# A change to a kernel

A Trainium2 kernel in raw Bass. Each change is traced through the code before it is run; then its result is given, and at the end why.

## The inputs

From the reference program:

~~~python
kernel_name = 'mk_adj_preln_d2_adj_r2_aa3cb6'
~~~

The reference program's inputs, by name, type and shape:

~~~text
x: float32 [128, 128, 128]
adj: float32 [128, 128]
L0_gnn_W1: float32 [128, 128]
L0_gnn_b1: float32 [128]
L0_gnn_W2: float32 [128, 128]
L0_gnn_b2: float32 [128]
L1_gnn_Wg0: float32 [128, 128]
L1_gnn_bg0: float32 [128]
L1_gnn_Wg1: float32 [128, 128]
L1_gnn_bg1: float32 [128]
L1_gnn_Wih: float32 [4, 512, 128]
L1_gnn_Whh: float32 [4, 512, 128]
L1_gnn_bih: float32 [4, 512]
L1_gnn_bhh: float32 [4, 512]
~~~

## The kernel

This version passes the check below. Parts that the changes do not touch are left out, as marked.

~~~python
from contextlib import ExitStack
import concourse.bass as bass
from concourse import mybir
F32 = mybir.dt.float32
ALU = mybir.AluOpType
ACT = mybir.ActivationFunctionType
AX_X = mybir.AxisListType.X
N = 128
F = 16
LEAF = 16
LEVELS = 4
SPLITS = [[64], [32, 96], [16, 48, 80, 112]]
LANES = 2 * LEVELS
QR_SWEEPS = 16
DEFLATE = 8.0 * 2.0 ** -24
QR_EPS2 = (2.0 ** -24) ** 2
# ... lines 17 to 22 stand in the diff
STREAMS = 4
ROUNDS = BATCH // (GB * STREAMS)
GW = GB * D
SKIPS = 4
# ... lines 27 to 33 left out
class Tally:
    def __init__(self, sem, base=0):
        self.sem, self.base, self.n = sem, base, 0
# ... lines 37 to 40 left out
    def last(self, eng):
        eng.wait_ge(self.sem, self.base + self.n)
def build(nc, t_in, out):
    with ExitStack() as ctx:
        def sb(name, shape, dt=F32):
            return ctx.enter_context(nc.sbuf_tensor(name, shape, dt))
        def sem(name):
            return ctx.enter_context(nc.semaphore(name))
        banks = [ctx.enter_context(nc.psum_tensor(f"bank{i}", [128, 512], F32)) for i in range(8)]
        adj = sb("adj", [N, N])
        ident = sb("ident", [N, N + 1])
        ones = sb("ones", [N, N])
        below = sb("below", [N, N + 1])
        iota_f = sb("iota_f", [N, N])
        iota_p = sb("iota_p", [N, 1])
# ... lines 56 to 64 stand in the diff
        hB = sb("hB", [N, N])
        eB = sb("eB", [N, N])
        dB = sb("dB", [N, N])
        m = [sb(f"m{i}", [N, N]) for i in range(10)]
        PV = sb("PV", [N, 8 * GW])
        RC = sb("RC", [N, N * LANES])
        BIG = sb("BIG", [N, 8 * GW])
# ... lines 72 to 75 left out
        U = sb("U", [N, N])
# ... lines 77 to 85 left out
        X = sb("X", [N, BATCH, D])
# ... lines 87 to 93 left out
        bias = sb("bias", [N, 4 * SKIPS])
# ... lines 95 to 101 left out
        x_in = [sem(f"x_in{c}") for c in range(X_CHUNKS)]
        tables = sem("tables")
        weights_in = sem("weights_in")
# ... lines 105 to 111 stand in the diff
        ln_dev = sem("ln_dev")
        ln_done = sem("ln_done")
        eig_done = sem("eig_done")
        def per_stream(name):
            return [sem(f"{name}{i}") for i in range(STREAMS)]
        hid_ready, relu_ready = map(per_stream, ("hid", "relu"))
        out_ready, out_kept, back_ready, x1_ready = map(per_stream, ("o", "ok", "back", "x1"))
        h1_ready, mix_ready, mix_kept, lin_ready, lin_kept = map(per_stream, ("h1", "mix", "mixk", "lin", "link"))
        y_ready, z_ready, z_kept, conv_ready, H_ready = map(per_stream, ("y", "z", "zk", "conv", "H"))
        gates_ready, acts_ready, cell_part, cell_ready = map(per_stream, ("gates", "acts", "cellp", "cell"))
        tanh_ready, hidden_ready, turned_ready, sum_ready = map(per_stream, ("tanh", "hidden", "turned", "sum"))
# ... lines 123 to 130 left out
        consts = sem("consts")
        v_ = sem("v_")
        hv = sem("hv")
# ... lines 134 to 148 stand in the diff
        from_pe = sem("from_pe")
        rs_in = sem("rs_in")
        rs_out = sem("rs_out")
        st1, st2, tw = sem("st1"), sem("st2"), sem("tw")
        pool_s = sem("pool_s")
        pool_q = sem("pool_q")
        stv = sem("stv")
        q_in = sem("q_in")
        q_pe = sem("q_pe")
        q_act = sem("q_act")
# ... lines 159 to 175 stand in the diff
        d16, e16 = leaf[LP, 0:16], leaf[LP, 16:32]
        am = leaf[LP, 32:48]
        tmp = leaf[LP, 48:64]
        oh = leaf[LP, 64:80]
        runs = [leaf2[LP, 0:32], leaf2[LP, 32:64]]
        pick = leaf2[LP, 64:112].rearrange("p (c f) -> p c f", f=LEAF)
        sg = leaf[LP, 96:160]
        y16, span2, span4, span8, gam, neg16, prod, ratio, gain = (leaf3[LP, c * LEAF:(c + 1) * LEAF] for c in range(9))
        pair = leaf3[LP, 17 * LEAF:19 * LEAF].rearrange("p (b r c) -> p b r c", r=2, c=2)
        odd = leaf3[LP, 19 * LEAF:19 * LEAF + 8]
        four = leaf3[LP, 19 * LEAF + 8:19 * LEAF + 12].rearrange("p (r c) -> p r c", c=2)
        det, fresh, length, shrink, lift = (leaf3[LP, 11 * LEAF + c * (LEAF + 1):11 * LEAF + (c + 1) * (LEAF + 1)]
# ... lines 188 to 196 left out
        hT = [BIG[:, (6 + c) * GW:(7 + c) * GW] for c in range(2)]
        ring = [spare[:, (8 + c) * GW:(9 + c) * GW] for c in range(RING)]
        Q1, QH, QA, QU, QI, QV = (ahead[:, c * N:(c + 1) * N] for c in range(6))
# ... lines 200 to 222 left out
        def window(v, p, j, w0, nw):
            first = w0 * p + j
            return nodes(v)[:, first:first + (nw - 1) * p + 1:p, :]
        bank = [[banks[2 * i + c % 2][:] for c in range(4)] for i in range(STREAMS)]
# ... lines 227 to 234 left out
        def _(sp):
# ... lines 236 to 244 left out
            for t, name in ((b2B, "L0_gnn_b2"), (bg0B, "L1_gnn_bg0"), (bg1B, "L1_gnn_bg1")):
                sp.dma_start(t[:], t_in[name].rearrange("(a d) -> a d", a=1).to_broadcast([N, D])).then_inc(weights_in, 16)
# ... lines 247 to 260 left out
        def _(pool):
            p = Tally(consts)
            nc.gpsimd.memset(ones[:], 1.0).then_inc(pool_s, 1)
            pool.wait_ge(pool_s, 1)
            p.did(nc.gpsimd.affine_select(out=ident[:, 0:N], in_=ones[:], compare_op=ALU.is_equal, fill=0.0,
                                          base=0, pattern=[[-1, N]], channel_multiplier=1))
            p.did(nc.gpsimd.affine_select(out=below[:, 0:N], in_=ones[:], compare_op=ALU.is_gt, fill=0.0,
# ... lines 268 to 272 left out
            p.did(nc.gpsimd.iota(grid[:], pattern=[[1, F]], base=0, channel_multiplier=F,
                                 allow_small_or_imprecise_dtypes=True))
            p.did(nc.gpsimd.memset(leaf2[:], 1.0))
# ... lines 276 to 281 stand in the diff
            q = Tally(pool_q)
            def op(ins):
                q.did(ins)
                q.last(pool)
            op(nc.gpsimd.memset(S(NEG1, 2), -1.0))
            op(nc.gpsimd.memset(S(HALF, 2), 0.5))
            op(nc.gpsimd.memset(leaf3[LP, :], 1.0))
# ... lines 289 to 291 left out
            def go(ins):
                return q.did(ins)
# ... lines 294 to 402 left out
            nc.gpsimd.tensor_tensor(L(LFB), L(LF), L(LF + 1), ALU.subtract).then_inc(rs_out, 1)
# ... lines 404 to 406 left out
            nc.gpsimd.tensor_tensor(ln[:, 2, FIRST:BATCH], ln[:, 1, FIRST:BATCH],
                                    half[:].to_broadcast([N, BATCH - FIRST]), ALU.pow).then_inc(last_dev, 1)
        @block.scalar
        def _(act):
            act.wait_ge(rs_in, 1)
            nc.scalar.activation(sc[:, 6:7], sc[:, 4:5], ACT.Sqrt).then_inc(rs_out, 1)
            def x_statistics(b):
                total, lower, at = ln[:, 0, b:b + 1], ln[:, 3, b:b + 1], X[:, b, :]
                if b % (BATCH // X_CHUNKS) == 0:
                    act.wait_ge(x_in[b // (BATCH // X_CHUNKS)], 16)
                nc.scalar.activation(QP[0], at, ACT.Copy, accum_out=total).then_inc(stats_done, 1)
                act.wait_ge(stats_done, 3 * b + 1)
                nc.scalar.activation(lower, total, ACT.Copy, scale=-1.0 / D).then_inc(stats_done, 1)
# ... lines 420 to 439 stand in the diff
            nc.scalar.activation(ln[:, 2, :], ln[:, 1, :], ACT.Sqrt).then_inc(ln_dev, 1)
            copy = ACT.Copy
            act.wait_ge(q_pe, 1)
            nc.scalar.activation(QA, banks[3][:, 0:N], copy).then_inc(q_act, 1)
            act.wait_ge(q_pe, 2)
            nc.scalar.activation(QI, banks[6][:, 0:N], copy).then_inc(q_act, 1)
            act.wait_ge(q_pe, 3)
            nc.scalar.activation(QU, banks[4][:, 0:N], copy).then_inc(q_act, 1)
            act.wait_ge(q_pe, 4)
            nc.scalar.activation(h_neg[:], banks[5][:, 0:1], copy, scale=-1.0).then_inc(q_act, 1)
            for e in range(1, DOUBLINGS + 2):
                if e <= DOUBLINGS:
                    act.wait_ge(q_pe, squares_done(e))
# ... lines 453 to 455 left out
                if e > 1:
                    act.wait_ge(q_pe, sum_done(e - 1))
                    nc.scalar.activation(QI, banks[6][:, 0:N], copy).then_inc(q_act, 1)
            act.wait_ge(q_pe, sum_done(DOUBLINGS) + 1)
            act.wait_ge(q_act, 4)
            nc.scalar.activation(QV, banks[3][:, 0:N], copy, scale=h_neg[:]).then_inc(q_act, 1)
            act.wait_ge(q_pe, sum_done(DOUBLINGS) + 2)
            nc.scalar.activation(QT[:], banks[4][:, 0:N], copy).then_inc(q_act, 1)
            for c in range(2 * SKIPS):
                act.wait_ge(w_turned, c + 1)
                nc.scalar.activation(wT[:, c // SKIPS, c % SKIPS, :], banks[c % 2][:], ACT.Copy).then_inc(w_kept, 1)
            act.wait_ge(ln_done, 1)
            scale = sc[:, SCALE:SCALE + 1]
            nc.scalar.activation(pair_step[:, 1:, 1, 1, 0:LEVELS], EV[:, :, 1:N - 2:2].rearrange("p l b -> p b l"),
                                 ACT.Square, scale=scale).then_inc(ln_dev, 1)
            nc.scalar.activation(pair_step[:, 1:, 1, 1, LEVELS:LANES],
                                 EV[:, :, ::-1][:, :, 2:N:2].rearrange("p l b -> p b l"),
                                 ACT.Square, scale=scale).then_inc(ln_dev, 1)
            nc.scalar.activation(inner[:, :, 0:LEVELS], EV[:, :, 0:N:2].rearrange("p l b -> p b l"),
                                 ACT.Square, scale=scale).then_inc(ln_dev, 1)
            nc.scalar.activation(inner[:, :, LEVELS:LANES], EV[:, :, ::-1][:, :, 1:N:2].rearrange("p l b -> p b l"),
                                 ACT.Square, scale=scale).then_inc(ln_dev, 1)
            act.wait_ge(small_turned, 1)
            nc.scalar.activation(adjT[:], banks[0][:, 0:N], ACT.Copy).then_inc(w_kept, 1)
            nc.scalar.activation(bias[:], banks[0][:, N:N + 4 * SKIPS], ACT.Copy).then_inc(w_kept, 1)
            act.wait_ge(small_turned, 2)
            nc.scalar.activation(G0[:], banks[1][:, 0:N], ACT.Copy).then_inc(w_kept, 1)
            act.wait_ge(ln_done, 1)
            def turn_norm(g):
                for b in range(GB):
                    at = slice(g * GB + b, g * GB + b + 1)
                    ins = nc.scalar.activation(hs[g % STREAMS][:, b * D:(b + 1) * D], X[:, g * GB + b, :],
                                               ACT.Relu, bias=ln[:, 3, at], scale=ln[:, 2, at])
# ... lines 489 to 495 stand in the diff
                                     ACT.Copy).then_inc(first_kept, 1)
            for g in range(GROUPS + 2):
                if g < GROUPS:
# ... lines 499 to 504 left out
            nc.scalar.activation(sc[:, 24:28], sc[:, 20:24], ACT.Sqrt).then_inc(rs_out, 1)
            def batch(it, i, b):
                return it * (STREAMS * GB) + (i * GB + b)
            def normalize(it, i, b, done):
                at = bass.ds(batch(it, i, b), 1)
# ... lines 510 to 513 left out
            for it in range(ROUNDS):
                for i in range(STREAMS):
                    act.wait_ge(hid_ready[i], it + 1)
                    nc.scalar.activation(linS[i], bank[i][3 * it % 2], ACT.Relu, bias=b1[:, 0:1]).then_inc(relu_ready[i], 1)
                if it == ROUNDS - 2:
                    act.wait_ge(ln_var, 2)
                    nc.scalar.activation(ln[:, 2, 0:FIRST], ln[:, 1, 0:FIRST], ACT.Sqrt).then_inc(ln_dev, 1)
# ... lines 521 to 525 left out
            def gates(it, c, i, qs):
                p, j, _, nw = CELLS[c]
                T = GB * nw
                for q in qs:
                    if q == GATE_F and j == 0:
                        continue
                    at = (p - 1) * 4 + q
                    last = nc.scalar.activation(gate_out[q][i][:, 0:T], gate(i, q, T),
                                                ACT.Tanh if q == GATE_G else ACT.Sigmoid, bias=bias[:, at:at + 1])
                if q == GATE_F:
                    last.then_inc(acts_ready[i], 1)
            def cell_tanh(it, c, i):
                T = GB * CELLS[c][3]
# ... lines 539 to 567 left out
        B = [b[:, 0:N] for b in banks]
        M = [x[:] for x in m]
        @block.tensor
        def _(pe):
            n = [0]
            def mms(*jobs):
                n[0] += 1
                pe.wait_ge(to_pe, n[0])
                for j in jobs:
                    if len(j) == 2:
                        last = nc.tensor.transpose(j[0], j[1], ident[:, 0:N])
                    else:
                        last = nc.tensor.matmul(j[0], j[1], j[2], start=True, stop=True)
                last.then_inc(from_pe, 1)
            def keep_clock(n, spot):
# ... lines 583 to 602 stand in the diff
            pe.wait_ge(consts, 8)
            nc.tensor.matmul(banks[3][:, 0:1], adj[:], ones[:, 0:1], start=True, stop=True).then_inc(from_pe, 1)
            keep_clock(8, B[5])
            mms((B[4], ones[:], M[4]))
# ... lines 607 to 624 stand in the diff
                pe.wait_ge(q_act, powers_kept(e - 1) if e > 1 else 3)
                if e < DOUBLINGS:
                    nc.tensor.matmul(B[3], low, up, start=True, stop=True)
                if e <= DOUBLINGS:
                    nc.tensor.matmul(B[4], up, low, start=True, stop=True).then_inc(q_pe, 1)
                if e > 1:
                    pe.wait_ge(q_act, sum_kept(e - 2))
                    nc.tensor.matmul(B[6], low, QI, start=True, stop=False)
                    nc.tensor.matmul(B[6], ident[:, 0:N], QI, start=False, stop=True).then_inc(q_pe, 1)
            pe.wait_ge(q_act, sum_kept(DOUBLINGS))
            nc.tensor.matmul(B[3], QI, QU, start=True, stop=True).then_inc(q_pe, 1)
            pe.wait_ge(q_act, sum_kept(DOUBLINGS) + 1)
            nc.tensor.matmul(B[4], QU, QV, start=True, stop=False)
            nc.tensor.matmul(B[4], ident[:, 0:N], ident[:, 0:N], start=False, stop=True).then_inc(q_pe, 1)
            pe.wait_ge(weights_in, 16 * (2 * SKIPS + 10))
            for c in range(2 * SKIPS):
                if c >= 2:
                    pe.wait_ge(w_kept, c - 1)
                for q in range(4):
                    last = nc.tensor.transpose(banks[c % 2][:, q * D:(q + 1) * D], w_nat[:, c // SKIPS, c % SKIPS, q, :],
                                               ident[:, 0:N])
                last.then_inc(w_turned, 1)
            pe.wait_ge(w_kept, 2 * SKIPS)
            nc.tensor.transpose(banks[0][:, 0:N], adj[:], ident[:, 0:N])
            K = 4 * SKIPS
            nc.tensor.matmul(banks[0][:, N:N + K], bias_nat[:, 0, :], ident[0:K, 0:K], start=True, stop=False)
            nc.tensor.matmul(banks[0][:, N:N + K], bias_nat[:, 1, :], ident[0:K, 0:K],
                             start=False, stop=True).then_inc(small_turned, 1)
            pe.wait_ge(w_kept, 2 * SKIPS + 2)
            nc.tensor.matmul(banks[1][:, 0:N], bg0B[:], adjT[:], start=True, stop=True).then_inc(small_turned, 1)
# ... lines 655 to 667 stand in the diff
                    last = nc.tensor.matmul(banks[4 + g % 2][:, b * D:(b + 1) * D], hT[g % 2][:, b * D:(b + 1) * D], W1[:],
                                            start=True, stop=True)
                last.then_inc(first_ready, 1)
            for g in range(GROUPS + 1):
                if g == 7:
                    for c in range(2):
                        pe.wait_ge(stv, c + 1)
                        ins = nc.tensor.matmul(banks[6][:, 0:1], BIG[:, c * N:(c + 1) * N], ones[:, 0:1],
# ... lines 676 to 683 left out
            pe.wait_ge(first_kept, GROUPS)
            def also(*jobs):
                for j in jobs:
                    last = nc.tensor.matmul(j[0], j[1], j[2], start=True, stop=True)
                last.then_inc(from_pe, 1)
# ... lines 689 to 709 left out
            for it in range(ROUNDS):
                for i in range(STREAMS):
                    g = it * STREAMS + i
                    for b in range(GB):
                        last = nc.tensor.matmul(bank[i][3 * it % 2][:, b * N:(b + 1) * N], X[:, g * GB + b, :], U[:],
                                                start=True, stop=True)
                    last.then_inc(hid_ready[i], 1)
                for i in range(STREAMS):
# ... lines 718 to 720 left out
                    for b in range(GB):
                        last = nc.tensor.matmul(bank[i][(3 * it + 1) % 2][:, b * D:(b + 1) * D],
                                                linS[i][:, b * N:(b + 1) * N], W2[:], start=True, stop=True)
                    last.then_inc(out_ready[i], 1)
# ... lines 725 to 729 left out
            def mix(it, i, later):
# ... lines 731 to 733 left out
                for b in range(GB):
                    last = nc.tensor.matmul(bank[i][0][:, b * N:(b + 1) * N], hs[i][:, b * D:(b + 1) * D], adjT[:],
                                            start=True, stop=True)
                last.then_inc(mix_ready[i], 1)
            def turn_back(it, i):
                pe.wait_ge(hidden_ready[i], it * len(CELLS) + len(CELLS))
                for b in range(GB):
                    last = nc.tensor.transpose(bank[i][1][:, b * D:(b + 1) * D], nodes(HS[i])[:, :, b],
                                               ident[:, 0:N])
                last.then_inc(turned_ready[i], 1)
# ... lines 744 to 746 left out
            def zed(it, i):
                pe.wait_ge(y_ready[i], it + 1)
                for b in range(GB):
                    last = nc.tensor.matmul(bank[i][3][:, b * D:(b + 1) * D], yS[i][:, b * N:(b + 1) * N], Wg1[:],
                                            start=True, stop=True)
                last.then_inc(z_ready[i], 1)
            def conv(it, i):
                pe.wait_ge(z_kept[i], it + 1)
                for b in range(GB):
                    last = nc.tensor.matmul(bank[i][0][:, b * N:(b + 1) * N], zS[i][:, b * D:(b + 1) * D], adjT[:],
                                            start=True, stop=True)
                last.then_inc(conv_ready[i], 1)
            def cell(it, c, i):
                p, j, w0, nw = CELLS[c]
                T = GB * nw
# ... lines 762 to 770 left out
                for q in early:
                    last = nc.tensor.matmul(gate(i, q, T), wT[:, 0, p - 1, q * D:(q + 1) * D], xt,
                                            start=True, stop=(j == 0))
                if j:
                    pe.wait_ge(hidden_ready[i], it * len(CELLS) + c)
                    for q in early:
                        last = nc.tensor.matmul(gate(i, q, T), wT[:, 1, p - 1, q * D:(q + 1) * D],
                                                hS[i][:, 0:T], start=False, stop=True)
                for q in todo:
                    if q in early:
                        continue
                    last = nc.tensor.matmul(gate(i, q, T), wT[:, 0, p - 1, q * D:(q + 1) * D], xt,
                                            start=True, stop=(j == 0))
                    if j:
                        last = nc.tensor.matmul(gate(i, q, T), wT[:, 1, p - 1, q * D:(q + 1) * D],
                                                hS[i][:, 0:T], start=False, stop=True)
                last.then_inc(gates_ready[i], 1)
# ... lines 788 to 807 left out
        def _(dve):
# ... lines 809 to 811 left out
            def op(ins):
                t.did(ins)
                t.last(dve)
            def ask(ins):
                ins.then_inc(to_pe, 1)
                asked[0] += 1
                answered[0] += 1
                dve.wait_ge(from_pe, answered[0])
            def S(i, n=1):
                return sc[:, i:i + n]
            def total(dst, a, b, alu=ALU.add, junk=None):
                op(V.tensor_tensor_reduce(out=(m[9][:] if junk is None else junk), in0=a, in1=b, scale=1.0, scalar=0.0,
# ... lines 824 to 832 stand in the diff
            op(V.tensor_reduce(S(1), adj[:], AX_X, ALU.add))
            total(S(2), adj[:], I)
            op(V.tensor_tensor(S(3), S(1), S(2), ALU.subtract))
# ... lines 836 to 839 left out
            V.tensor_scalar(S(4), S(3), TINY, None, ALU.max).then_inc(rs_in, 1)
            t.did(V.scalar_tensor_tensor(out=M[5], in0=I, scalar=S(3), in1=adj[:], op0=ALU.mult, op1=ALU.subtract))
            dve.wait_ge(rs_in, 1)
            dve.wait_ge(rs_out, 1)
            op(V.reciprocal(S(6), S(6)))
            op(V.tensor_tensor(S(7), S(6), S(6), ALU.mult))
            op(V.tensor_tensor(S(7), S(7), S(4), ALU.mult))
            op(V.tensor_scalar(S(7), S(7), -0.5, 1.5, ALU.mult, ALU.add))
            op(V.tensor_scalar(S(7), S(7), S(6), S(5), ALU.mult, ALU.mult))
            ask(V.tensor_scalar(M[4], I, S(7), None, ALU.mult))
# ... lines 850 to 943 stand in the diff
                ins.then_inc(to_pe, 1)
                asked[0] += 1
                answered[0] += 1
                return answered[0]
            def also():
                answered[0] += 1
                return answered[0]
            def hear(answer):
# ... lines 952 to 961 stand in the diff
                mean, var, off = ln[:, 0, r], ln[:, 1, r], ln[:, 3, r]
                op(V.tensor_tensor(mean, st[:, 1, :], st[:, 4, :], ALU.subtract))
# ... lines 964 to 968 left out
            def inverse(r):
                mean, var, inv, off = (ln[:, c, r] for c in range(4))
                op(V.reciprocal(inv, inv))
# ... lines 972 to 980 left out
            n_e = go(V.scalar_tensor_tensor(out=M[0], in0=eB[:], scalar=-1.0, in1=eB[:], op0=ALU.mult, op1=ALU.max))
            n_E = go(V.tensor_copy(EV[:], eB[:].unsqueeze(1).to_broadcast([N, LEVELS, N])))
            dve.wait_ge(v_, n_dB)
            n_D = go(V.tensor_copy(D4[:], dB[:].unsqueeze(1).to_broadcast([N, LEVELS, N])))
            dve.wait_ge(v_, n_e)
# ... lines 986 to 996 left out
            n_h = go(V.tensor_reduce(S(HI), M[4], AX_X, ALU.max))
# ... lines 998 to 1005 left out
            dve.wait_ge(v_, n_h)
            n_h = go(V.tensor_scalar(S(H1), S(HI), S(LO), 1.001 / (N * F), ALU.subtract, ALU.mult))
            dve.wait_ge(v_, n_h)
            n_sc = go(V.tensor_scalar(S(SCALE), S(H1), N * F / (8 * 1.001), 1e-12, ALU.mult, ALU.max))
            for l in range(LEVELS - 1):
# ... lines 1011 to 1013 left out
                n_s = go(V.tensor_scalar(wrow[:, l, right], eB[:, left], 0.0, -2.0, ALU.is_ge, ALU.mult))
                go(V.tensor_scalar(wrow[:, 3 + l, left], M[0][:, left], 2.0 ** 0.5, None, ALU.mult))
                go(V.tensor_scalar(wrow[:, 3 + l, right], M[0][:, left], 2.0 ** 0.5, None, ALU.mult))
                if l == 0:
                    dve.wait_ge(v_, n_h)
                    n_h = go(V.scalar_tensor_tensor(out=S(LO), in0=S(H1), scalar=-0.5, in1=S(LO),
# ... lines 1020 to 1022 left out
                dve.wait_ge(v_, n_s)
# ... lines 1024 to 1052 left out
            def sturm(sem):
                op(V.tensor_scalar(XS, XG[:], S(SCALE), None, ALU.mult))
                points = XS.unsqueeze(1).to_broadcast([N, PAIRS // 2, F])
                for half_of, one in ((UPPER, 0), (LOWER, 1)):
                    go(V.tensor_tensor(det[:, half_of, 0, :], DS2[:, half_of, 1 - one:2 - one].to_broadcast([N, PAIRS // 2, F]),
                                       points, ALU.subtract))
                    n_a = go(V.tensor_tensor(step_of[:, half_of, 1, 0, :],
                                             DS2[:, half_of, one:one + 1].to_broadcast([N, PAIRS // 2, F]),
                                             points, ALU.subtract))
                dve.wait_ge(v_, n_a)
                n_a = go(V.tensor_tensor(step_of[:, :, 0, 0, :], det[:, :, 0, :], step_of[:, :, 1, 0, :], ALU.mult))
                go(V.tensor_tensor(step_of[:, :, 0, 1, :], det[:, :, 0, :], step_of[:, :, 1, 1, :], ALU.mult))
                dve.wait_ge(v_, n_a)
# ... lines 1066 to 1127 left out
            for f in range(2, F):
                c = f % 2
                dve.wait_ge(v_, n_b[c])
                ins = V.scalar_tensor_tensor(out=below_j[c], in0=iota_f[:], scalar=cnt[:, f:f + 1], in1=below_j[c],
# ... lines 1132 to 1150 left out
            STRETCH = PAIRS // 8
# ... lines 1152 to 1163 left out
            def twisted(sem):
# ... lines 1165 to 1168 left out
                for lanes, rows in ((slice(0, LEVELS), D4[:]), (slice(LEVELS, LANES), D4[:, :, ::-1])):
                    go(V.tensor_scalar(pair_step[:, :, 1, 0, lanes], rows[:, :, 0:N:2].rearrange("p l b -> p b l"),
                                       S(SCALE), S(LAMS), ALU.mult, ALU.subtract))
                    n_s = go(V.tensor_scalar(second[:, :, lanes], rows[:, :, 1:N:2].rearrange("p l b -> p b l"),
                                             S(SCALE), S(LAMS), ALU.mult, ALU.subtract))
                dve.wait_ge(v_, n_s)
                n_s = go(V.tensor_tensor(pair_step[:, :, 0, 0, :], second, pair_step[:, :, 1, 0, :], ALU.mult))
                go(V.tensor_tensor(pair_step[:, 1:, 0, 1, :], second[:, 1:, :], pair_step[:, 1:, 1, 1, :], ALU.mult))
                dve.wait_ge(v_, n_s)
# ... lines 1178 to 1183 left out
                for b in range(1, PAIRS):
                    dve.wait_ge(sem, told)
                    before = minor[:, b - 1, :, :]
                    if b % STRETCH == 0:
                        k, live = b // STRETCH, split_at[2 * b] + 1
# ... lines 1189 to 1195 left out
                        before = entry[:, k]
# ... lines 1197 to 1214 left out
                n_e = go(V.reciprocal(over_entry, entry[:, :, 0, :]))
# ... lines 1216 to 1219 left out
                dve.wait_ge(v_, n_e)
# ... lines 1221 to 1223 left out
                n_r = go(V.tensor_tensor(ratio[:, ::STRETCH, 0, :], entry[:, :, 0, :], over[:, ::STRETCH, 1, :], ALU.mult))
# ... lines 1225 to 1418 left out
            def cell(it, c, i):
                p, j, _, nw = CELLS[c]
                T = GB * nw
# ... lines 1422 to 1430 left out
            def hidden(it, c, i):
                p, j, w0, nw = CELLS[c]
                T = GB * nw
# ... lines 1434 to 1509 left out
~~~

## The check

Each version is built for the chip and then run in the instruction-level simulator with its race detector on. The run must end, and the outputs must be finite and agree with the reference within bounds. A version can fail by a data race, a semaphore race, a deadlock, NaN or inf, wrong values, a read of memory that it has not written, or a refusal by the build. The simulator fills memory that was never written with NaN and refuses most reads of bytes that still belong to an earlier tile. The race detector takes semaphore waits and drains, with what follows from them, as order. Queue order serves between TensorE's matmuls and transposes, except in the row-tile case below; on another engine it does not order a compute instruction's write after an earlier compute instruction's read, whatever the distance. It also counts as data races, when nothing orders them, two engines on one PSUM bank and 32-partition quadrant, reads included; two matmuls from different row tiles of one tiling mode into one bank and quadrant; and two Pool instructions in which different Q7 cores both read or both write the same 16 partitions, the cores being counted from each operand's start partition. A wait on an engine's compute instruction covers its earlier compute instructions. Most reads of SBUF or PSUM bytes last written under another tensor's name are refused, padding included.

## Change 1, to the kernel above

~~~diff
--- before.py
+++ after.py
@@ -17,6 +17,8 @@
 TINY = 1e-30
 REGULAR = 1e-12
 REFINES = 3
+NUDGE = 1e-10
+FLOOR = 1e-26
 HELD = 4
 BATCH, D = 128, 128
 GB = 4
@@ -56,9 +58,13 @@
         grid = sb("grid", [N, F])
         Lap = sb("Lap", [N, N])
         A = sb("A", [N, N])
-        uB = sb("uB", [N, 2, N])
-        UC = sb("UC", [N, N, 3])
-        Um = UC[:, :, 2]
+        rowsB = sb("rowsB", [N, 3 * N])
+        Um = sb("Um", [N, N])
+        invB = sb("invB", [N, N, 2])
+        uyB = sb("uyB", [N, N])
+        ytB = sb("ytB", [N, N])
+        nudge = sb("nudge", [N, N])
+        floor = sb("floor", [N, 1])
         wB = sb("wB", [N, N])
         sc = sb("sc", [N, 64])
         h_neg = sb("h_neg", [N, 1])
@@ -105,7 +111,7 @@
         w_turned = sem("w_turned")
         w_kept = sem("w_kept")
         small_turned = sem("small_turned")
-        normed, turned_h, h_kept, first_ready, first_kept = map(sem, ("normed", "turned_h", "h_kept", "first", "firstk"))
+        normed, turned_h, hT_kept, first_ready, first_kept = map(sem, ("normed", "turned_h", "hT_kept", "first", "firstk"))
         ring_in = [sem(f"ring_in{c}") for c in range(RING)]
         last_dev = sem("last_dev")
         ln_var = sem("ln_var")
@@ -134,15 +140,15 @@
         x_ready = sem("x_ready")
         xb_ready = sem("xb_ready")
         s_ready = sem("s_ready")
-        sg_ready = sem("sg_ready")
-        row_ready = sem("row_ready")
-        pb_ready = sem("pb_ready")
+        yrow_ready = sem("yrow_ready")
+        ycol_ready = sem("ycol_ready")
+        inv_ready = sem("inv_ready")
+        h_kept = sem("h_kept")
+        taken = sem("taken")
         sigma_ready = sem("sigma_ready")
-        e_ready = sem("e_ready")
         u_ready = sem("u_ready")
         p_ready = sem("p_ready")
         a_ready = sem("a_ready")
-        acol_ready = sem("acol_ready")
         leaf_ready = sem("leaf_ready")
         leaf_sign = sem("leaf_sign")
         to_pe = sem("to_pe")
@@ -159,17 +165,24 @@
         stored = sem("stored")
         block = ctx.enter_context(nc.Block())
         STEPS = N - 1
-        ST, DEN, SGE1, SGE, K3, NHP, PT, R, ACOL = range(10, 19)
-        MU = 8
-        HUM, HU, HV, HG = range(20, 24)
+        XL, HX, T1, E1, KAPPA, V_, ACOL, YM, HN = range(10, 19)
         def two_sigma(k):
             return sc[:, 24 + k % 2:25 + k % 2]
         def sign(k):
             return sc[:, 26 + k % 2:27 + k % 2]
-        def half_x(k):
-            return sc[:, 28 + k % 2:29 + k % 2]
+        def u_row(k):
+            at = (1 + k % 2) * N
+            return rowsB[:, at:at + N]
+        def s_and_ut(k):
+            step = (1 + k % 2) * N + 1
+            return rowsB[:, k:k + step + 1:step]
+        ROW, COLUMN, Y_T, Y_COL = range(4)
+        def taken_by(k, what):
+            return 1 + 4 * k + what + 1 - (2 if k + 1 == STEPS and what == Y_T else 0)
+        alpha = invB[:, :, 0]
+        eta = invB[:, :, 1]
         def live(k):
-            return slice(k + 1, N)
+            return slice(k + 2, N)
         def S_(i):
             return sc[:, i:i + 1]
         LP = slice(0, 1)
@@ -276,6 +289,7 @@
             p.did(nc.gpsimd.memset(sg, 1.0))
             p.did(nc.gpsimd.memset(half[:], 0.5))
             pool.wait_ge(consts, 8)
+            nc.gpsimd.tensor_scalar(nudge[:], ident[:, 0:N], NUDGE, None, ALU.mult).then_inc(pool_s, 1)
             pool.wait_ge(leaf_ready, 1)
             S = lambda i, n=1: sg[:, i:i + n]
             PAR, NEG1, HALF, P_, OG = 0, 2, 4, 14, 18
@@ -420,20 +434,27 @@
                 act.wait_ge(stats_done, 3 * b + 2)
                 nc.scalar.activation(QP[1], at, ACT.Square, bias=lower,
                                      accum_out=ln[:, 1, b:b + 1]).then_inc(stats_done, 1)
+            act.wait_ge(yrow_ready, 1)
+            nc.scalar.activation(dB[:, 0:1], banks[6][:, 0:1], ACT.Copy).then_inc(taken, 1)
             for k in range(STEPS):
                 t = k + 1
                 act.wait_ge(s_ready, k + 1)
-                nc.scalar.activation(two_sigma(k), banks[7][:, 1:2], ACT.Sqrt, scale=4.0).then_inc(sigma_ready, 1)
-                nc.scalar.activation(half_x(k), banks[7][:, 0:1], ACT.Abs, scale=0.5).then_inc(sigma_ready, 1)
-                nc.scalar.activation(S_(ST), banks[7][:, 1:2], ACT.Copy, bias=TINY).then_inc(sigma_ready, 1)
-                act.wait_ge(a_ready, k + 1)
-                nc.scalar.activation(S_(ACOL), A[:, t:t + 1], ACT.Copy, scale=below[:, t:t + 1]).then_inc(acol_ready, 1)
+                nc.scalar.activation(two_sigma(k), banks[7][:, 1:2], ACT.Sqrt, bias=floor[:], scale=4.0).then_inc(sigma_ready, 1)
                 if t + 1 < N:
                     act.wait_ge(xb_ready, k + 1)
-                    nc.scalar.activation(uB[:, k % 2, t + 1:N], banks[0][:, t + 1:N], ACT.Copy).then_inc(row_ready, 1)
-                act.wait_ge(sg_ready, k + 1)
-                act.wait_ge(sigma_ready, 3 * k + 1)
-                nc.scalar.activation(eB[:, k:k + 1], sign(k), ACT.Identity, scale=two_sigma(k)).then_inc(e_ready, 1)
+                    nc.scalar.activation(u_row(k)[:, t + 1:N], banks[0][:, t + 1:N], ACT.Copy, scale=-1.0).then_inc(taken, 1)
+                    act.wait_ge(a_ready, k + 1)
+                    nc.scalar.activation(S_(ACOL), A[:, t:t + 1], ACT.Copy, scale=below[:, t:t + 1]).then_inc(taken, 1)
+                act.wait_ge(yrow_ready, k + 2)
+                nc.scalar.activation(ytB[:, t:t + 1], banks[2][:, t:t + 1], ACT.Copy).then_inc(taken, 1)
+                if t + 1 < N:
+                    act.wait_ge(ycol_ready, k + 1)
+                    nc.scalar.activation(S_(YM), banks[4][:, 0:1], ACT.Copy, scale=below[:, t:t + 1]).then_inc(taken, 1)
+                act.wait_ge(inv_ready, k + 1)
+                nc.scalar.activation(hB[:, k:k + 1], alpha[:, t:t + 1], ACT.Copy, scale=eta[:, t:t + 1]).then_inc(h_kept, 1)
+                if t + 1 < N:
+                    act.wait_ge(h_kept, 2 * k + 1)
+                    nc.scalar.activation(S_(HN), hB[:, k:k + 1], ACT.Copy, scale=eta[:, t:t + 1]).then_inc(h_kept, 1)
                 for b in range(stat_at(k), stat_at(k + 1)):
                     x_statistics(b)
             act.wait_ge(ln_var, 1)
@@ -489,7 +510,7 @@
                 ins.then_inc(normed, 1)
             def turn_keep(g):
                 act.wait_ge(turned_h, g + 1)
-                nc.scalar.activation(hT[g % 2], banks[g % 2][:], ACT.Copy).then_inc(h_kept, 1)
+                nc.scalar.activation(hT[g % 2], banks[g % 2][:], ACT.Copy).then_inc(hT_kept, 1)
             def first_keep(g):
                 act.wait_ge(first_ready, g + 1)
                 nc.scalar.activation(X[:, g * GB:(g + 1) * GB, :], batches(banks[4 + g % 2][:]),
@@ -583,20 +604,26 @@
                 for _ in range(n):
                     nc.tensor.matmul(spot, ones[:], ones[:], start=True, stop=True)
             def householder(k):
+                t = k + 1
+                from_t = slice(t, N)
+                x_c = ident[:, N:N + 1]
+                x_wide = x_c.to_broadcast([N, N])
+                idle = (1800 - 12 * (N - t)) // 512 + 1
                 pe.wait_ge(x_ready, k + 1)
-                t = k + 1
-                x_wide = ident[:, N:N + 1].to_broadcast([N, N])
-                u_c = UC[:, k, 2:3]
                 nc.tensor.matmul(banks[7][:, 0:2], x_wide, ident[:, t:N + 1:N - t], start=True, stop=True).then_inc(s_ready, 1)
                 if t + 1 < N:
                     nc.tensor.matmul(banks[0][:, t + 1:N], x_wide, ident[:, t + 1:N], start=True, stop=True).then_inc(xb_ready, 1)
                 keep_clock(1, B[5])
-                pe.wait_ge(u_ready, k + 1)
                 pe.wait_ge(a_ready, k + 1)
-                nc.tensor.matmul(banks[1][:, live(k)], u_c.to_broadcast([N, N]), A[:, live(k)],
-                                 start=True, stop=True).then_inc(pb_ready, 1)
-                nc.tensor.matmul(banks[2][:, 0:1], A[:], u_c, start=True, stop=True).then_inc(p_ready, 1)
-                keep_clock(4, B[5])
+                if k:
+                    pe.wait_ge(taken, taken_by(k - 1, Y_T))
+                nc.tensor.matmul(banks[2][:, from_t], x_wide, A[:, from_t], start=True, stop=True).then_inc(yrow_ready, 1)
+                if t + 1 < N:
+                    nc.tensor.matmul(banks[4][:, 0:1], A[:], x_c, start=True, stop=True).then_inc(ycol_ready, 1)
+                    pe.wait_ge(u_ready, k + 1)
+                    nc.tensor.matmul(banks[1][:, from_t], Um[:, k:k + 1].to_broadcast([N, N]), A[:, from_t],
+                                     start=True, stop=True).then_inc(p_ready, 1)
+                keep_clock(idle - 1, B[5])
             pe.wait_ge(pool_s, 1)
             keep_clock(3, B[5])
             pe.wait_ge(adj_in, 16)
@@ -607,18 +634,16 @@
             keep_clock(1, B[5])
             mms((B[3], M[6]))
             keep_clock(5, B[5])
-            for k in range(LEAF):
+            pe.wait_ge(a_ready, 1)
+            nc.tensor.matmul(banks[6][:, 0:1], ident[:, 0:1].to_broadcast([N, N]), A[:, 0:1], start=True, stop=True).then_inc(yrow_ready, 1)
+            for k in range(STEPS):
                 householder(k)
-            mms((B[3], ones[:], M[2]))
-            keep_clock(6, B[5])
-            for k in range(LEAF, STEPS):
-                householder(k)
-            mms((B[3], ones[:], M[2]), (B[4], Um, Um))
+            mms((B[4], Um[:], Um[:]))
             pe.wait_ge(q_in, 1)
             nc.tensor.transpose(B[3], Q1, ident[:, 0:N]).then_inc(q_pe, 1)
             nc.tensor.matmul(B[6], Q1, ident[:, 0:N], start=True, stop=False)
             nc.tensor.matmul(B[6], ident[:, 0:N], ident[:, 0:N], start=False, stop=True).then_inc(q_pe, 1)
-            nc.tensor.transpose(B[4], Um, ident[:, 0:N]).then_inc(q_pe, 1)
+            nc.tensor.transpose(B[4], Um[:], ident[:, 0:N]).then_inc(q_pe, 1)
             nc.tensor.matmul(banks[5][:, 0:1], hB[:], ident[:, 0:1], start=True, stop=True).then_inc(q_pe, 1)
             for e in range(1, DOUBLINGS + 2):
                 up, low = (QA, Q1) if e == 1 else (QP[(e - 1) % 2], QL[(e - 1) % 2])
@@ -655,13 +680,13 @@
             def turn(g):
                 pe.wait_ge(normed, g + 1)
                 if g >= 2:
-                    pe.wait_ge(h_kept, g - 1)
+                    pe.wait_ge(hT_kept, g - 1)
                 for b in range(GB):
                     last = nc.tensor.transpose(banks[g % 2][:, b * D:(b + 1) * D], hs[g % STREAMS][:, b * D:(b + 1) * D],
                                                ident[:, 0:N])
                 last.then_inc(turned_h, 1)
             def first_product(g):
-                pe.wait_ge(h_kept, g + 1)
+                pe.wait_ge(hT_kept, g + 1)
                 if g >= 2:
                     pe.wait_ge(first_kept, g - 1)
                 for b in range(GB):
@@ -824,9 +849,10 @@
                                           op0=ALU.mult, op1=alu, accum_out=dst))
             I = ident[:, 0:N]
             op(V.memset(sc[:], 0.0))
-            op(V.memset(eB[:], 0.0))
+            op(V.memset(rowsB[:], 0.0))
             op(V.memset(hB[:], 0.0))
-            op(V.memset(UC[:], 0.0))
+            op(V.memset(Um[:], 0.0))
+            op(V.memset(floor[:], FLOOR))
             op(V.memset(wrow[:], 0.0))
             dve.wait_ge(adj_in, 16)
             dve.wait_ge(consts, 8)
@@ -850,94 +876,85 @@
             ask(V.scalar_tensor_tensor(out=M[6], in0=M[5], scalar=S(7), in1=B[4], op0=ALU.mult, op1=ALU.mult))
             op(V.tensor_tensor(Lap[:], M[6], B[3], ALU.add))
             op(V.tensor_scalar(Lap[:], Lap[:], 0.5, None, ALU.mult))
-            op(V.tensor_tensor(ident[:, N:N + 1], Lap[:, 0:1], below[:, 0:1], ALU.mult))
+            dve.wait_ge(pool_s, 2)
+            V.scalar_tensor_tensor(out=ident[:, N:N + 1], in0=Lap[:, 0:1], scalar=below[:, 0:1], in1=nudge[:, 1:2],
+                                   op0=ALU.mult, op1=ALU.add).then_inc(x_ready, 1)
             V.tensor_copy(A[:], Lap[:]).then_inc(a_ready, 1)
-            V.tensor_copy(sc[:, 40:41], sc[:, 1:2]).then_inc(x_ready, 1)
-            op(V.tensor_copy(UC[:, 0:N - 1, 0], below[:, 1:N]))
             h = Tally(hv)
             def step(ins):
                 h.did(ins)
                 return h.n
-            def householder(k, before):
+            def reflector(k):
                 t = k + 1
-                nxt = slice(t, t + 1)
-                uk = uB[:, k % 2]
-                h_k = hB[:, k:k + 1]
+                last = t + 1 == N
+                x_c, x_t = ident[:, N:N + 1], banks[7][:, 0:1]
+                sg, sigma2 = sign(k), two_sigma(k)
+                minus_s, minus_ut = rowsB[:, k:k + 1], u_row(k)[:, t:t + 1]
+                dve.wait_ge(x_ready, k + 1)
+                n_xl = step(V.tensor_tensor(S(XL), x_c, below[:, t:t + 1], ALU.mult))
+                dve.wait_ge(s_ready, k + 1)
+                n_sg = step(V.tensor_scalar(sg, x_t, 0.0, 0.5, ALU.is_lt, ALU.subtract))
+                dve.wait_ge(sigma_ready, k + 1)
+                dve.wait_ge(hv, n_sg)
+                n_s = step(V.tensor_scalar(minus_s, sg, sigma2, None, ALU.mult))
+                n_ut = step(V.scalar_tensor_tensor(out=minus_ut, in0=sg, scalar=sigma2, in1=x_t,
+                                                   op0=ALU.mult, op1=ALU.subtract))
+                dve.wait_ge(hv, n_s)
+                V.scalar_tensor_tensor(out=Um[:, k:k + 1], in0=ident[:, t:t + 1], scalar=minus_s, in1=x_c,
+                                       op0=ALU.mult, op1=ALU.subtract).then_inc(u_ready, 1)
+                dve.wait_ge(hv, n_ut)
+                V.reciprocal(invB[:, t, :], s_and_ut(k)).then_inc(inv_ready, 1)
+                dve.wait_ge(inv_ready, k + 1)
+                n_hx = step(V.tensor_scalar(S(HX), S(XL), alpha[:, t:t + 1], eta[:, t:t + 1], ALU.mult, ALU.mult))
+                if not last:
+                    dve.wait_ge(taken, taken_by(k, ROW))
+                dve.wait_ge(yrow_ready, k + 2)
+                n_uy = step(V.tensor_tensor_reduce(out=wB[:, t:N], in0=banks[2][:, t:N], in1=u_row(k)[:, t:N], scale=1.0,
+                                                   scalar=0.0, op0=ALU.mult, op1=ALU.add, accum_out=uyB[:, t:t + 1]))
+                if last:
+                    return
+                dve.wait_ge(taken, taken_by(k, Y_COL))
+                dve.wait_ge(hv, n_uy)
+                n_t1 = step(V.scalar_tensor_tensor(out=S(T1), in0=S(HX), scalar=uyB[:, t:t + 1], in1=S(YM),
+                                                   op0=ALU.mult, op1=ALU.add))
+                dve.wait_ge(hv, n_t1)
+                V.tensor_scalar(x_c, S(T1), alpha[:, t:t + 1], nudge[:, t + 1:t + 2], ALU.mult, ALU.add).then_inc(x_ready, 1)
+            def update(k):
+                t = k + 1
                 x_c = ident[:, N:N + 1]
-                u_c = UC[:, k, 2:3]
-                u_t = uk[:, nxt]
-                sigma2, sg = two_sigma(k), sign(k)
-                x_t = banks[7][:, 0:1]
-                dve.wait_ge(sigma_ready, 3 * k + 1)
-                dve.wait_ge(hv, before)
-                V.scalar_tensor_tensor(out=u_c, in0=S(SGE), scalar=sigma2, in1=x_c,
-                                       op0=ALU.mult, op1=ALU.add).then_inc(u_ready, 1)
-                dve.wait_ge(sigma_ready, 3 * k + 3)
-                V.tensor_scalar(sg, x_t, 0.0, 0.5, ALU.is_ge, ALU.subtract).then_inc(sg_ready, 1)
-                n_den = step(V.scalar_tensor_tensor(out=S(DEN), in0=half_x(k), scalar=sigma2, in1=S(ST),
-                                                    op0=ALU.mult, op1=ALU.add))
-                dve.wait_ge(sg_ready, k + 1)
-                n_ut = step(V.scalar_tensor_tensor(out=u_t, in0=sg, scalar=sigma2, in1=x_t, op0=ALU.mult, op1=ALU.add))
-                dve.wait_ge(hv, n_den)
-                n_h = step(V.reciprocal(h_k, S(DEN)))
-                dve.wait_ge(hv, n_ut)
-                n_mu = step(V.tensor_scalar(S(MU, 2), UC[:, k, 0:2], u_t, None, ALU.mult))
-                dve.wait_ge(hv, n_h)
-                dve.wait_ge(u_ready, k + 1)
-                dve.wait_ge(acol_ready, k + 1)
-                n_hu = step(V.tensor_tensor(S(HUM, 2), UC[:, k, 1:3], h_k.to_broadcast([N, 2]), ALU.mult))
-                dve.wait_ge(hv, n_mu)
-                if t + 1 < N:
-                    dve.wait_ge(row_ready, k + 1)
-                step(V.tensor_tensor(S(HV, 2), S(MU, 2), h_k.to_broadcast([N, 2]), ALU.mult))
-                dve.wait_ge(pb_ready, k + 1)
-                dve.wait_ge(hv, n_hu)
-                n_pt = step(V.scalar_tensor_tensor(out=S(PT), in0=B[1][:, nxt], scalar=S(HUM), in1=S(ACOL),
-                                                   op0=ALU.mult, op1=ALU.subtract))
-                step(V.tensor_tensor_reduce(out=wB[:, live(k)], in0=banks[1][:, live(k)], in1=uk[:, live(k)],
-                                            scale=h_k, scalar=0.0, op0=ALU.mult, op1=ALU.add, accum_out=S(K3)))
-                dve.wait_ge(hv, n_pt)
+                dve.wait_ge(x_ready, k + 2)
+                dve.wait_ge(taken, taken_by(k, COLUMN))
+                n_e = step(V.tensor_scalar(S(E1), x_c, S(ACOL), eta[:, t:t + 1], ALU.subtract, ALU.mult))
                 dve.wait_ge(p_ready, k + 1)
-                n_r = step(V.scalar_tensor_tensor(out=S(R), in0=banks[2][:, 0:1], scalar=S(HV), in1=S(PT),
+                dve.wait_ge(h_kept, 2 * k + 2)
+                n_k = step(V.tensor_scalar(S(KAPPA), banks[1][:, t:t + 1], S(HN), None, ALU.mult))
+                step(V.scalar_tensor_tensor(out=A[:, live(k)], in0=banks[1][:, live(k)], scalar=S(HX), in1=A[:, live(k)],
+                                            op0=ALU.mult, op1=ALU.add))
+                dve.wait_ge(hv, n_k)
+                n_v = step(V.scalar_tensor_tensor(out=S(V_), in0=Um[:, k:k + 1], scalar=S(KAPPA), in1=S(E1),
                                                   op0=ALU.mult, op1=ALU.add))
-                n_nhp = step(V.scalar_tensor_tensor(out=S(NHP), in0=banks[2][:, 0:1], scalar=-1.0, in1=h_k,
-                                                    op0=ALU.mult, op1=ALU.mult))
-                dve.wait_ge(hv, n_r)
-                V.scalar_tensor_tensor(out=x_c, in0=S(HG), scalar=S(K3), in1=S(R),
-                                       op0=ALU.mult, op1=ALU.subtract).then_inc(x_ready, 1)
-                dve.wait_ge(hv, n_nhp)
-                n_a = step(V.scalar_tensor_tensor(out=A[:, live(k)], in0=uk[:, live(k)], scalar=S(NHP), in1=A[:, live(k)],
-                                                  op0=ALU.mult, op1=ALU.add))
-                n_wb = step(V.scalar_tensor_tensor(out=wB[:, live(k)], in0=uk[:, live(k)], scalar=S(K3),
-                                                   in1=banks[1][:, live(k)], op0=ALU.mult, op1=ALU.subtract))
-                following = prepare(k + 1) if k + 1 < STEPS else None
-                dve.wait_ge(hv, max(n_a, n_wb))
-                V.scalar_tensor_tensor(out=A[:, live(k)], in0=wB[:, live(k)], scalar=S(HU), in1=A[:, live(k)],
+                dve.wait_ge(hv, n_v)
+                V.scalar_tensor_tensor(out=A[:, live(k)], in0=u_row(k)[:, live(k)], scalar=S(V_), in1=A[:, live(k)],
                                        op0=ALU.mult, op1=ALU.add).then_inc(a_ready, 1)
-                return following
-            def prepare(k):
-                dve.wait_ge(x_ready, k + 1)
-                n_sge1 = step(V.tensor_scalar(S(SGE1), ident[:, N:N + 1], 0.0, 0.5, ALU.is_ge, ALU.subtract))
-                step(V.tensor_tensor(UC[:, k, 1:2], ident[:, N:N + 1], below[:, k + 1:k + 2], ALU.mult))
-                dve.wait_ge(hv, n_sge1)
-                return step(V.tensor_tensor(S(SGE), S(SGE1), ident[:, k + 1:k + 2], ALU.mult))
-            before = prepare(0)
+            def diagonal(out, r, junk):
+                op(V.tensor_tensor(junk, alpha[r], uyB[r], ALU.mult))
+                op(V.tensor_tensor(junk, ytB[r], junk, ALU.subtract))
+                op(V.tensor_tensor(out, junk, alpha[r], ALU.mult))
             for k in range(LEAF):
-                before = householder(k, before)
-            dve.wait_ge(e_ready, LEAF)
-            dve.wait_ge(a_ready, LEAF + 1)
-            dve.wait_ge(x_ready, LEAF + 1)
-            ask(V.tensor_tensor(M[2], A[:], I, ALU.mult))
-            op(V.tensor_copy(d16, banks[3][LP, 0:LEAF]))
-            op(V.tensor_tensor(e16, eB[LP, 0:LEAF], eB[LP, 0:LEAF], ALU.mult))
+                reflector(k)
+                update(k)
+            dve.wait_ge(taken, taken_by(LEAF - 2, Y_T))
+            op(V.tensor_copy(d16[:, 0:1], dB[LP, 0:1]))
+            diagonal(d16[:, 1:LEAF], (LP, slice(1, LEAF)), tmp[:, 0:LEAF - 1])
+            op(V.tensor_tensor(e16, rowsB[LP, 0:LEAF], rowsB[LP, 0:LEAF], ALU.mult))
             op(V.memset(e16[:, LEAF - 1:LEAF], 0.0))
-            op(V.scalar_tensor_tensor(out=S(8), in0=eB[:, LEAF - 1:LEAF], scalar=-1.0, in1=eB[:, LEAF - 1:LEAF],
+            op(V.scalar_tensor_tensor(out=S(8), in0=rowsB[:, LEAF - 1:LEAF], scalar=-1.0, in1=rowsB[:, LEAF - 1:LEAF],
                                       op0=ALU.mult, op1=ALU.max))
             V.tensor_tensor(d16[:, LEAF - 1:LEAF], d16[:, LEAF - 1:LEAF], sc[LP, 8:9], ALU.subtract).then_inc(leaf_ready, 1)
             for k in range(LEAF, STEPS):
-                before = householder(k, before)
-            dve.wait_ge(e_ready, STEPS)
-            dve.wait_ge(a_ready, N)
+                reflector(k)
+                if k + 1 < STEPS:
+                    update(k)
             def go(ins):
                 return t.did(ins)
             def tell(ins):
@@ -952,10 +969,15 @@
                 dve.wait_ge(from_pe, answer)
             def told():
                 dve.wait_ge(to_pe, asked[0])
-            rows = tell(V.tensor_tensor(M[2], A[:], I, ALU.mult))
-            op(V.scalar_tensor_tensor(out=QH, in0=hB[:], scalar=-1.0, in1=below[:, 0:N], op0=ALU.mult, op1=ALU.mult))
+            dve.wait_ge(u_ready, STEPS)
+            rows = tell(V.tensor_scalar(eB[:], rowsB[:, 0:N], -1.0, None, ALU.mult))
+            dve.wait_ge(h_kept, 2 * STEPS - 1)
+            n_QH = go(V.scalar_tensor_tensor(out=QH, in0=hB[:], scalar=-1.0, in1=below[:, 0:N], op0=ALU.mult, op1=ALU.mult))
+            dve.wait_ge(taken, taken_by(STEPS - 1, Y_T))
+            diagonal(dB[:, 1:N], (slice(0, N), slice(1, N)), M[2][:, 1:N])
+            n_dB = t.n
             hear(rows)
-            n_dB = go(V.tensor_copy(dB[:], B[3]))
+            dve.wait_ge(v_, n_QH)
             V.tensor_tensor(Q1, B[4], QH, ALU.mult).then_inc(q_in, 1)
             def variance(r):
                 st = stats[:].rearrange("p b s -> p s b")[:, :, r]
~~~

### Trace

1. The diff in order:
- Constants NUDGE and FLOOR.
- Buffers: uB and UC go. rowsB [128,384], Um, invB, uyB, ytB, nudge and floor arrive, with small growth.
- The old h_kept (the hT copies) becomes hT_kept, and a new h_kept serves hB.
- Semaphores: sg_ready, row_ready, pb_ready, e_ready and acol_ready go. yrow_ready, ycol_ready, inv_ready and taken arrive.
- Helpers u_row, s_and_ut, taken_by, alpha and eta; live(k) becomes k+2..N.
- Pool: nudge from ident, pool_s to 2.
- ACT: sigma from bank 7, row from bank 0, column from A, y_t from bank 2, YM from bank 4, hB and HN.
- PE: householder writes banks 7, 0, 2, 4 and 1. One starting matmul goes to bank 6.
- DVE: memsets, reflector, update and diagonal, and the tail that forms eB, QH and dB.

2. Do the counts of `taken` meet `taken_by`? ACT adds 1 before the loop (bank 6 into dB). At k=0 it adds row 2, column 3, y_t 4, y_col 5. The formula 1+4k+what+1 gives 2, 3, 4, 5. At k=60 the row is 242, which also agrees. At k=126, t=127, so only y_t is issued: 1+504+1=506. The formula gives 1+504+2+1-2=506. These agree.

3. Do the others agree? h_kept gets two per k and one at k=126, total 253 = 2*STEPS-1. yrow_ready is 1 before the loop and k+2 after step k. x_ready is 1, then k+2 from reflector(k) for k up to 125, so PE's wait for 127 at k=126 is met. a_ready is 1, then k+2 from update(k), and PE's wait for 127 is met too. u_ready and inv_ready reach 127; p_ready and ycol_ready reach 126, and only k<126 waits on them. No circular wait appears: PE needs u_ready only after yrow and ycol, and DVE gives u_ready before waiting on either.

4. Indices: at k=0, s_and_ut has step 129 and selects columns 0 and 129, which are -s and u_row(0)[1]. At k=1, step is 257: columns 1 and 258 = 256+2, correct. At k=126, 126 and 255 = 128+127, correct. `invB[:, t, :]` receives two values per partition. idle at t=1 is 276//512+1=1, so keep_clock(0) issues nothing; at t=127 it is 4. No negative value occurs.

5. Are A's accesses ordered? update(k) writes A[:, k+2:]. PE's reads are the y row (DVE waits `yrow_ready, k + 2`), the y column (ACT reads bank 4 after ycol_ready, and DVE waits taken_by(k, Y_COL)) and the u product (`p_ready, k + 1`). ACT reads column k+1, outside the written range, after a_ready k+1. Closed.

6. Is x_c rewritten under a reader? The new x_c is written after taken_by(k, Y_COL), which follows PE's last matmul with x_c. The Um operation that reads it precedes the reciprocal, whose inv_ready DVE waits for. Closed. nudge comes from Pool after consts 8, and DVE waits pool_s 2; floor is memset by DVE well before x_ready leads to s_ready.

7. Bank 7, with three engines. PE writes `banks[7][:, 0:2]` and increments s_ready. ACT runs `act.wait_ge(s_ready, k + 1)`, then Sqrt from `banks[7][:, 1:2]`, then sigma_ready. DVE runs `dve.wait_ge(s_ready, k + 1)` and then `V.tensor_scalar(sg, x_t, ...)` with x_t = `banks[7][:, 0:1]`. Does anything put ACT's read before or after this DVE read? DVE's `sigma_ready, k + 1` wait stands after the n_sg instruction. ACT's sigma instruction waits only on s_ready; its earlier waits concern previous steps. At k=0 both become free at s_ready=1, on all 128 partitions, in one bank. The columns differ, but the Trainium skill's PSUM page says collisions go by bank and quadrant, with reads against reads included. The removed code read x_t only after `sigma_ready, 3 * k + 3`, hence after all ACT reads of the bank. That order has gone. The later n_ut read is behind sigma_ready and is ordered; n_sg is not.

8. Bank 2 gives a second case. ACT copies `banks[2][:, t:t + 1]` after yrow_ready k+2. DVE's tensor_tensor_reduce reads `banks[2][:, t:N]` after taken_by(k, ROW) and the same yrow_ready k+2. At k=0 the ROW wait is 2, while ACT's y_t copy is increment 4, so DVE is not behind it. ACT is not behind DVE either: none of its preceding waits, xb_ready and a_ready k+1 among them, covers this DVE read. The waits on Y_COL come after DVE's read. At k=126 the ROW wait is absent as well. These reads are unordered in one bank and quadrant.

9. Remaining places. Bank 0: PE rewrites it for k+1 after x_ready k+2, which follows ACT's row copy through taken. Bank 4: the same chain covers YM. Bank 1: only DVE reads, and the next PE write waits a_ready k+2. Bank 2's next write waits taken Y_T, and x_ready covers DVE's read. YM and ACOL are rewritten by ACT only after ycol_ready k+2 and a_ready k+2, which follow DVE's uses. HN follows inv_ready k+2, after update(k). QH is now waited before Q1, and M[2] is written before it is read.

10. Weighing: counts, indices and buffer lifetimes hold, and no unwritten read appears in the printed lines. Two PSUM bank conflicts between ACT and DVE reads stand, the first at k=0 in bank 7 and the next in bank 2. Neither depends on data, and no wait orders either of them. The forecast is a data race reported in the first Householder step, at bank 7.

Verdict before the run: it fails with a data race (chance of passing: 6 in 100).

### Result

The version failed with a data race.

~~~text
PsumBankConflict: PSUM bank conflict (core 0): Activation READ(bank7) and the earlier DVE READ(bank7) both use PSUM bank 7, partitions 0-31, and nothing orders them: the earlier instruction is DVE instruction #27 and engine Activation is only synchronized with DVE instructions through #25.
Prior Instruction I-10076 : DVE TensorScalarPtr wait:S[s_ready]>=1 out=[dt.float32@sc_set+26:[[64, 128], [1, 1]]] in=[dt.float32@bank7_set:[[512, 128], [1, 1]], 0, 0.5] op0=AluOpType.is_lt reverse0=False op1=AluOpType.subtract reverse1=False apply_transpose=False is_tensor_scalar_addr=False is_scalar_tensor_tensor=False is_tensor_tensor_scan=False negate_second_output=False  update:S[hv]++1
Current Instruction I-2288 : ACT Activation wait:S[s_ready]>=1 out=[dt.float32@sc_set+24:[[64, 128], [1, 1]]] in=[dt.float32@bank7_set+1:[[512, 128], [1, 1]], dt.float32@floor_set:[[1, 128], [1, 1]], 4, 0] func=ActivationFunctionType.Sqrt  update:S[sigma_ready]++1
~~~

## Trying a fix

Step 7 found this: the message's bank 7 pair is Sqrt's read against `n_sg`, with Activation synchronized through DVE #25, not #27. Waits must put DVE behind ACT in banks 7 and 2. Additionally, the tail's `diagonal` needs a wait for the last `n_uy`.

~~~diff
--- before.py
+++ after.py
@@ -894,6 +894,6 @@
                 n_xl = step(V.tensor_tensor(S(XL), x_c, below[:, t:t + 1], ALU.mult))
                 dve.wait_ge(s_ready, k + 1)
+                dve.wait_ge(sigma_ready, k + 1)
                 n_sg = step(V.tensor_scalar(sg, x_t, 0.0, 0.5, ALU.is_lt, ALU.subtract))
-                dve.wait_ge(sigma_ready, k + 1)
                 dve.wait_ge(hv, n_sg)
                 n_s = step(V.tensor_scalar(minus_s, sg, sigma2, None, ALU.mult))
@@ -907,6 +907,5 @@
                 dve.wait_ge(inv_ready, k + 1)
                 n_hx = step(V.tensor_scalar(S(HX), S(XL), alpha[:, t:t + 1], eta[:, t:t + 1], ALU.mult, ALU.mult))
-                if not last:
-                    dve.wait_ge(taken, taken_by(k, ROW))
+                dve.wait_ge(taken, taken_by(k, Y_T))
                 dve.wait_ge(yrow_ready, k + 2)
                 n_uy = step(V.tensor_tensor_reduce(out=wB[:, t:N], in0=banks[2][:, t:N], in1=u_row(k)[:, t:N], scale=1.0,
@@ -975,4 +974,5 @@
             n_QH = go(V.scalar_tensor_tensor(out=QH, in0=hB[:], scalar=-1.0, in1=below[:, 0:N], op0=ALU.mult, op1=ALU.mult))
             dve.wait_ge(taken, taken_by(STEPS - 1, Y_T))
+            h.last(dve)
             diagonal(dB[:, 1:N], (slice(0, N), slice(1, N)), M[2][:, 1:N])
             n_dB = t.n
~~~

DVE now reads bank 7 after Sqrt and bank 2 after the y_t copy; PE's next writes still follow both readers. No cycle arises: ACT's y_t copy needs only PE results and `a_ready` from the preceding update, and at k=126 the count is 506. `h.last(dve)` orders `uyB[:, 127]` before its read. The remaining risk is a hidden fault in later code or the output bounds under the new recurrence, so a pass is likely but not certain. Chance of passing: 83 in 100.

The patched version passed the check.

The pass confirms that the patched version as a whole is ordered and stays within the bounds; it was not run on a chip. Real waits cure the fault, giving up the overlap of each pair of reads. No run tested the `banks[2]` or `h.last(dve)` hunk alone.

"Waits must put DVE behind ACT" is too strong: the reverse order also serves. "needs only" omits the preceding step's `act.wait_ge(inv_ready, k + 1)` and the `x_in` waits in `x_statistics`. DVE gives the first before this step's new waits, the DMAs behind the second stand in left-out lines, and the passing run shows no deadlock.

## Why change 1 failed

The deciding rule stands in the check: two engines on one PSUM bank and 32-partition quadrant need an order, reads included. Before the change, a later count of `sigma_ready` protected DVE's first read of `x_t`, and in the printed step only DVE read `banks[2]`.

On a chip the run is harmed if the reads overlap: the Trainium skill's PSUM page reports `PSUM_COLLISION`, status 1004, and mostly wrong read data for ScalarE against VectorE reads.

The trace in hindsight. The forecast before the first run was right, and step 7 decided it. Step 8's conflict in bank 2 was not reported by a run of its own; the patched version orders it with `taken_by(k, Y_T)`.

Step 10 is false in "buffer lifetimes hold": at k=126 `reflector` returns without waiting for `n_uy`, which writes `uyB[:, 127]`. The first operation of the final `diagonal` reads that column, and no printed DVE wait before it covers `n_uy`; `hear(rows)` comes later. No run reported this third unordered access either; the patched version has `h.last(dve)` there.

To carry over. When a change adds a PSUM access, or moves one to another engine or ahead of a wait, check that every other engine's access to that bank and quadrant is ordered with it, even at other columns. Also check that a loop's early return on its last trip does not skip the only wait that covers a write which later code reads.
